# A change to a kernel

A Trainium2 kernel in Tile for eight cores. Each change is traced through the code before it is run; then its result is given, and at the end why.

## The inputs

From the reference program:

~~~python
kernel_name = 'mk_early_fusion_d1_tok_img256_r4_e97e09'
~~~

The reference program's inputs, by name, type and shape, before any split over the cores:

~~~text
x: bfloat16 [32, 1, 224, 224]
txt: bfloat16 [32, 32, 64]
L0_tok_W: bfloat16 [64, 64]
L0_tok_b: bfloat16 [64]
L0_attn_Wq: bfloat16 [64, 64]
L0_attn_bq: bfloat16 [64]
L0_attn_Wk: bfloat16 [64, 64]
L0_attn_bk: bfloat16 [64]
L0_attn_Wv: bfloat16 [64, 64]
L0_attn_bv: bfloat16 [64]
L0_ffn_router_w1: bfloat16 [64, 32]
L0_ffn_router_b1: bfloat16 [32]
L0_ffn_router_w2: bfloat16 [32, 6]
L0_ffn_router_b2: bfloat16 [6]
L0_ffn_expert_w1: bfloat16 [6, 64, 64]
L0_ffn_expert_b1: bfloat16 [6, 64]
L0_ffn_expert_w2: bfloat16 [6, 64, 64]
L0_ffn_expert_b2: bfloat16 [6, 64]
L0_ffn_expert_w3: bfloat16 [6, 64, 64]
L0_ffn_expert_b3: bfloat16 [6, 64]
~~~

## The kernel

This version passes the check below.

~~~python
import numpy as np
import ml_dtypes
from concourse import bass, mybir
from concourse.libnrt import PhysicalAddress, get_dma_mask_from_physical, logical_to_physical_core_id
F32 = mybir.dt.float32
BF = mybir.dt.bfloat16
ACTF = mybir.ActivationFunctionType
ALU = mybir.AluOpType
AX = mybir.AxisListType
I32 = mybir.dt.int32
ENG = mybir.EngineType
D = 64
NT = 7
TP = 117
TOK = NT * TP
TW = 832
NP = 480
EPS = 1e-5
BLK = ((0, 4), (4, 7))
N_RANKS = 8
T_A = (50.0 / 64.0) ** 8
T_C = (20.0 / 8.0) ** 2
def input_shard_spec():
    ax = ("core_a", "core_b", "hbm")
    return {"x": (ax, None, None, None), "txt": (ax, None, None)}
def _consts():
    eye = np.eye(128, dtype=np.float32)
    c = np.zeros((128, 256), np.float32)
    c[:64, 0:64] = c[:64, 64:128] = np.eye(64) - 1.0 / 64
    c[:64, 128:192] = c[:64, 192:256] = np.eye(64)
    one = np.zeros((128, 2), np.float32)
    one[:64, 0] = one[64:, 1] = 1.0 / 64
    tie = np.zeros((128, 12), np.float32)
    tie[96, :] = np.tile((5 - np.arange(6)) * 2e-6, 2)
    return np.concatenate([eye, c, one, tie, np.ones((128, 128))], axis=1).astype(ml_dtypes.bfloat16)
def _spread():
    m = np.zeros((128, 2, 3, 2, 64), np.float32)
    for h in range(2):
        for e in range(6):
            m[64 * h + e, h, e // 2, e % 2, :] = 1.0
    return m.reshape(128, 768).astype(ml_dtypes.bfloat16)
def _peers(arm):
    rank = arm.logical % N_RANKS
    base = arm.logical - rank
    phys = [logical_to_physical_core_id(base + r, arm.node_id_4) for r in range(N_RANKS)]
    dst = PhysicalAddress.from_phys(phys[0], node_id=arm.node_id_4)
    masks = [get_dma_mask_from_physical(p, phys[0]) for p in phys]
    return rank, dst, masks
def kernel(tc, ins, outs):
    nc = tc.nc
    out = outs[0]
    names = {k.replace("L0_", ""): v for k, v in ins.items()}
    act = nc.scalar.activation
    dve = nc.vector
    mm = nc.tensor.matmul
    with (
        tc.sbuf_pool(name="wts", bufs=1) as wp,
        tc.sbuf_pool(name="data", bufs=1) as dp,
        tc.sbuf_pool(name="small", bufs=2) as sp,
        tc.psum_pool(name="pss", bufs=2) as pss,
        tc.psum_pool(name="pso", bufs=1) as pso,
        tc.psum_pool(name="psb", bufs=2) as psb,
        tc.psum_pool(name="psa", bufs=1) as psa,
    ):
        turn = [0]
        def gps(name, tag="b"):
            if tag == "any":
                tag = "abbc"[turn[0] % 4]
                turn[0] += 1
            pool = pss if tag == "s" else psb if tag == "b" else psa
            return pool.tile([128, 512], F32, name=name, tag=tag)
        nc.scalar.preload_act_table_set("natural_log_exp_and_others")
        x_sb = dp.tile([112, 8 * 224], BF, name="x_sb")
        nc.sync.dma_start(
            out=x_sb[:],
            in_=names["x"][:, :, :, :].rearrange("b c (h p) w -> (b c h) (p w)", p=8),
        )
        cst = wp.tile([128, 526], BF, name="cst")
        ctab = nc.inline_tensor(_consts(), name="ctab")
        nc.scalar.dma_start(out=cst[:], in_=ctab[:, :])
        ident = cst[:, 0:128]
        Cm = cst[0:64, 128:192]
        CmD = cst[0:64, 128:256]
        I64 = cst[0:64, 0:64]
        I64D = cst[0:64, 256:384]
        mean1 = cst[:, 384:386]
        w_qkv = wp.tile([64, 5, 64], BF, name="w_qkv")
        for j in (3, 4):
            nc.scalar.dma_start(out=w_qkv[:, j, :], in_=names["tok_W"][:, :])
        WD = w_qkv[:, 3:5, :].rearrange("d a k -> d (a k)")
        txt_sb = dp.tile([128, 64], BF, name="txt_sb")
        nc.sync.dma_start(out=txt_sb[:], in_=names["txt"][:, :, :].rearrange("b n d -> (b n) d"))
        bcol = wp.tile([64, 3], BF, name="bcol")
        for j, n in enumerate(("tok_b", "attn_bv", "attn_bq")):
            nc.gpsimd.dma_start(out=bcol[:, j : j + 1], in_=names[n][:].unsqueeze(1))
        for j, n in enumerate(("attn_Wq", "attn_Wk", "attn_Wv")):
            nc.sync.dma_start(out=w_qkv[:, j, :], in_=names[n][:, :])
        Wq, Wk, Wv = (w_qkv[:, j, :] for j in range(3))
        bds = wp.tile([128, 5, 128], BF, name="bds")
        dve.memset(bds[:], 0.0)
        wcbd, wbd, cbd, abd, wr1 = (bds[:, j, :] for j in range(5))
        xpT = dp.tile([128, 2, TW], BF, name="xpT")
        dve.memset(xpT[:], 0.0)
        epst = wp.tile([128, 1], F32, name="epst")
        dve.memset(epst[:], EPS)
        xh = [dp.tile([128, TW], BF, name=f"xh{q}") for q in range(2)]
        sqs = [dp.tile([128, TW], BF, name=f"sq{q}") for q in range(2)]
        xc = [dp.tile([128, TW], BF, name=f"xc{q}") for q in range(2)]
        V = [dp.tile([128, NT, 2, 65], BF, name=f"V{q}") for q in range(2)]
        G = [dp.tile([128, 2, TOK], BF, name=f"G{q}") for q in range(2)]
        adj = dp.tile([128, TOK], BF, name="adj")
        nc.gpsimd.memset(adj[:], 0.0)
        xadd = dp.tile([128, 1], F32, name="xadd")
        nc.gpsimd.memset(xadd[:], 0.0)
        xk1 = dp.tile([128, TW], BF, name="xk1")
        wv2 = wp.tile([128, 128], BF, name="wv2")
        nc.gpsimd.memset(wv2[:], 0.0)
        for q in range(2):
            nc.gpsimd.memset(xh[q][:, TOK:TW], 0.0)
            nc.gpsimd.memset(xc[q][:, TOK:TW], 0.0)
            nc.gpsimd.memset(sqs[q][:, TOK:TW], 0.0)
            nc.gpsimd.memset(V[q][:, :, :, 64:65], 1.0)
            nc.gpsimd.memset(G[q][:], 0.0)
            if q == 0:
                w1raw = wp.tile([64, 416], BF, name="w1raw")
                nc.gpsimd.dma_start(
                    out=w1raw[:, 0:384].rearrange("d (e h) -> d e h", e=6),
                    in_=names["ffn_expert_w1"][:, :, :].rearrange("e d h -> d e h"),
                )
                nc.gpsimd.dma_start(out=w1raw[:, 384:416], in_=names["ffn_router_w1"][:, :])
        w1p = wp.tile([128, 2, 384], BF, name="w1p")
        nc.gpsimd.memset(w1p[:], 0.0)
        w2bd = wp.tile([128, 3, 128], BF, name="w2bd")
        nc.gpsimd.memset(w2bd[:], 0.0)
        wr2 = wp.tile([128, 12], BF, name="wr2")
        nc.gpsimd.memset(wr2[:], 0.0)
        b3bd = wp.tile([128, 2, 2, 64], BF, name="b3bd")
        nc.gpsimd.memset(b3bd[:], 0.0)
        b3r = wp.tile([128, 64], BF, name="b3r")
        nc.gpsimd.memset(b3r[:], 0.0)
        b2bd = wp.tile([128, 3, 130], BF, name="b2bd")
        nc.gpsimd.memset(b2bd[:], 0.0)
        w2v = names["ffn_expert_w2"][:, :, :].rearrange("(k s) h f -> s h k f", s=2)
        for s in range(2):
            nc.sync.dma_start(out=w2bd[64 * s : 64 * s + 64, :, 64 * s : 64 * s + 64], in_=w2v[s])
        w3 = wp.tile([128, 3, 64], BF, name="w3")
        nc.sync.dma_start(
            out=w3[:], in_=names["ffn_expert_w3"][:, :, :].rearrange("(k s) f o -> (s f) k o", s=2)
        )
        b12 = wp.tile([128, 6], BF, name="b12")
        for j, n in enumerate(("ffn_expert_b1", "ffn_expert_b2")):
            nc.gpsimd.dma_start(
                out=b12[:, 3 * j : 3 * j + 3],
                in_=names[n][:, :].rearrange("(k s) h -> (s h) k", s=2),
            )
        br1 = wp.tile([64, 1], BF, name="br1")
        for s in range(2):
            nc.sync.dma_start(out=wr2[32 * s : 32 * s + 32, 6 * s : 6 * s + 6], in_=names["ffn_router_w2"][:, :])
            nc.gpsimd.dma_start(out=br1[32 * s : 32 * s + 32, :], in_=names["ffn_router_b1"][:].unsqueeze(1))
            nc.sync.dma_start(out=b3r[64 * s : 64 * s + 6, :], in_=names["ffn_expert_b3"][:, :])
            nc.sync.dma_start(out=wr2[64:65, 6 * s : 6 * s + 6], in_=names["ffn_router_b2"][:].unsqueeze(0))
        nc.sync.dma_start(out=wr2[96:97, :], in_=ctab[96:97, 386:398])
        def per_block(shape, name, n=4):
            return [dp.tile(shape, BF, name=f"{name}{j}") for j in range(n)]
        P = per_block([128, NT, 2, NP], "P", 2)
        h2T = per_block([128, NP], "h2T")
        sq2 = per_block([128, NP], "sq2")
        xh2 = per_block([128, NP], "xh2")
        rh = per_block([128, NP], "rh")
        wT = per_block([128, NP], "wT")
        wt = per_block([128, 4, 2, 64], "wt")
        wbc = per_block([128, 2, 3, NP], "wbc", 2)
        h1 = per_block([128, 2, 3, NP], "h1")
        h2w = per_block([128, 2, 3, NP], "h2w")
        for j in range(4):
            lo, hi = BLK[j % 2]
            n = (hi - lo) * TP
            if j < 2:
                nc.gpsimd.memset(P[j][:, :, :, n : n + 12], 0.0)
            for t in (h2T, sq2, wT):
                nc.gpsimd.memset(t[j][:, n : n + 12], 0.0)
            nc.gpsimd.memset(h2w[j][:, :, :, n : n + 12], 0.0)
            nc.gpsimd.memset(rh[j][0:64, n : n + 12], 0.0)
            nc.gpsimd.memset(rh[j][64:97, :], 1.0)
            nc.gpsimd.memset(wt[j][:], 0.0)
        spread = wp.tile([128, 2, 3, 128], BF, name="spread")
        stab = nc.inline_tensor(_spread(), name="stab")
        nc.sync.dma_start(out=spread[:].rearrange("p h k c -> p (h k c)"), in_=stab[:, :])
        h2r = {g: dp.tile([128, 2, 3, NP], BF, name=f"h2r{g}") for g in (2, 3)}
        mine, every = [], []
        for q in range(2):
            for j, (lo, hi) in enumerate(BLK):
                mine.append(dp.tile([128, 2, (hi - lo) * 64], BF, name=f"mine{q}{j}"))
                every.append(dp.tile([128, N_RANKS, 2 * (hi - lo) * 64], BF, name=f"every{q}{j}"))
                nc.gpsimd.memset(mine[-1][96:128], 0.0)
        ps = gps("ps_w", "any")
        mm(ps[:, 0:64], lhsT=WD, rhs=Cm, start=True, stop=True)
        mm(ps[:, 64:128], lhsT=WD, rhs=I64, start=True, stop=True)
        mm(ps[:, 128:192], lhsT=CmD, rhs=I64, start=True, stop=True)
        for s in range(2):
            r = slice(64 * s, 64 * s + 64)
            dve.tensor_copy(out=bds[r, 0:3, r], in_=ps[r, 0:192].rearrange("p (a b) -> p a b", a=3))
        ps = gps("ps_b", "any")
        mm(ps[:, 0:1], lhsT=CmD, rhs=bcol[:, 0:1], start=True, stop=True)
        mm(ps[:, 1:2], lhsT=I64D, rhs=bcol[:, 0:1], start=True, stop=True)
        mm(ps[:, 2:3], lhsT=I64D, rhs=bcol[:, 0:1], start=True, stop=False)
        mm(ps[:, 2:3], lhsT=I64D, rhs=bcol[:, 1:2], start=False, stop=True)
        bias = wp.tile([128, 4], F32, name="bias")
        dve.tensor_copy(out=bias[:, 0:3], in_=ps[:, 0:3])
        def attn_weights():
            ps = gps("ps_a1", "s")
            mm(ps[0:64, 0:64], lhsT=Wq, rhs=I64, start=True, stop=True)
            mm(ps[0:64, 64:128], lhsT=Wk, rhs=Cm, start=True, stop=True)
            mm(ps[0:64, 128:192], lhsT=Wv, rhs=I64, start=True, stop=True)
            qkT = wp.tile([64, 3, 2, 64], BF, name="qkT")
            dve.tensor_copy(
                out=qkT[:],
                in_=ps[0:64, 0:192].rearrange("p (a b) -> p a b", a=3).unsqueeze(2).to_broadcast([64, 3, 2, 64]),
            )
            qD, kD, vD = (qkT[:, a].rearrange("p a b -> p (a b)") for a in range(3))
            ps = gps("ps_a2", "s")
            mm(ps[:, 0:64], lhsT=qD, rhs=qkT[:, 1, 0, :], start=True, stop=True)
            mm(ps[:, 64:65], lhsT=kD, rhs=bcol[:, 2:3], start=True, stop=True)
            mm(ps[:, 128:192], lhsT=vD, rhs=I64, start=True, stop=True)
            dve.tensor_scalar(bias[:, 3:4], ps[:, 64:65], 0.125, None, op0=ALU.mult)
            for s in range(2):
                r = slice(64 * s, 64 * s + 64)
                dve.tensor_scalar(abd[r, r], ps[r, 0:64], 0.125, None, op0=ALU.mult)
                dve.tensor_copy(out=wv2[r, r], in_=ps[r, 128:192])
            am = wp.tile([64, 3, 64], BF, name="am")
            dve.tensor_scalar(am[:, 0, :], ps[0:64, 0:64], 0.125, None, op0=ALU.mult)
            ps = gps("ps_n1", "s")
            mm(ps[0:64, 0:64], lhsT=am[:, 0, :], rhs=am[:, 0, :], start=True, stop=True)
            dve.tensor_copy(out=am[:, 1, :], in_=ps[0:64, 0:64])
            ps = gps("ps_n2", "s")
            mm(ps[0:64, 0:64], lhsT=am[:, 1, :], rhs=am[:, 1, :], start=True, stop=True)
            dve.tensor_copy(out=am[:, 2, :], in_=ps[0:64, 0:64])
            bsq = wp.tile([64, 64], F32, name="bsq")
            rr = wp.tile([64, 2], F32, name="rr")
            dve.tensor_tensor(out=bsq[:], in0=am[:, 2, :], in1=am[:, 2, :], op=ALU.mult)
            dve.tensor_reduce(out=rr[:, 0:1], in_=bsq[:], axis=AX.X, op=ALU.add)
            dve.tensor_tensor(out=rr[:, 1:2], in0=bias[0:64, 3:4], in1=bias[0:64, 3:4], op=ALU.mult)
            rb = wp.tile([64, 2], BF, name="rb")
            dve.tensor_copy(out=rb[:], in_=rr[:])
            ps = gps("ps_n3", "s")
            mm(ps[:, 0:2], lhsT=cst[0:64, 398:526], rhs=rb[:], start=True, stop=True)
            ok = wp.tile([1, 2], F32, name="ok")
            dve.tensor_scalar(ok[:, 0:1], ps[0:1, 0:1], T_A, None, op0=ALU.is_le)
            dve.tensor_scalar(ok[:, 1:2], ps[0:1, 1:2], T_C, None, op0=ALU.is_le)
            flag = wp.tile([1, 1], I32, name="flag")
            dve.tensor_tensor(out=flag[:], in0=ok[:, 0:1], in1=ok[:, 1:2], op=ALU.mult)
            return flag
        flag = attn_weights()
        idv = ident[0:112, 0:112].rearrange("k (q h c) -> k q h c", q=2, h=2)
        xv = x_sb[:].rearrange("k (p w c) -> k w p c", p=8, c=8)
        xw = dp.tile([112, 28, 64], BF, name="xw")
        xwv = xw[:].rearrange("k w (p c) -> k w p c", c=8)
        for q4 in range(4):
            sl = slice(7 * q4, 7 * q4 + 7)
            eng = (dve.tensor_copy, nc.scalar.copy, dve.tensor_copy, dve.tensor_copy)[q4]
            eng(out=xwv[:, sl], in_=xv[:, sl])
        for q4 in range(4):
            ps = gps("ps_t", "any")
            for i in range(NT):
                for h in range(2):
                    mm(
                        ps[64 * h : 64 * h + 64, 56 * i : 56 * i + 56], lhsT=xw[:, 7 * q4 + i, :],
                        rhs=idv[:, :, h, :], start=True, stop=True,
                    )
            ov = xpT[:, :, 0:TOK].rearrange("k q (i p) -> k i q p", p=TP)[:, :, :, 0:112]
            ov = ov.rearrange("k i q (p r) -> k i q p r", r=4)[:, :, :, :, q4]
            iv = ps[:, 0:392].rearrange("k (i q p) -> k i q p", i=7, q=2)
            if q4 % 2:
                dve.tensor_copy(out=ov, in_=iv)
            else:
                nc.scalar.copy(out=ov, in_=iv)
        ps = gps("ps_txt", "any")
        idt = ident.rearrange("k (q h c) -> k q h c", q=2, h=2)
        for h in range(2):
            mm(ps[64 * h : 64 * h + 64, 0:64], lhsT=txt_sb[:], rhs=idt[:, :, h, :], start=True, stop=True)
        pv = ps[:, 0:64].rearrange("k (q n) -> k q n", q=2)
        ov = xpT[:, :, 0:TOK].rearrange("k q (i p) -> k q p i", p=TP)
        for q in range(2):
            dve.tensor_scalar(
                ov[:, q, 112:116, :], pv[:, q, 0:28].rearrange("k (p i) -> k p i", i=7),
                bias[:, 1:2], None, op0=ALU.subtract,
            )
        dve.tensor_scalar(ov[:, :, 116, 0:4], pv[:, :, 28:32], bias[:, 1:2], None, op0=ALU.subtract)
        bf = wp.tile([128, 10], F32, name="bf")
        def ffn_weights():
            ps = gps("ps_f1")
            mm(ps[:, 0:416], lhsT=CmD, rhs=w1raw[:], start=True, stop=True)
            for s in range(2):
                r = slice(64 * s, 64 * s + 64)
                dve.tensor_copy(out=w1p[r, s, :], in_=ps[r, 0:384])
                dve.tensor_copy(out=wr1[r, 32 * s : 32 * s + 32], in_=ps[r, 384:416])
            nc.gpsimd.tensor_copy(out=bf[:, 0:3], in_=b12[:, 0:3])
            nc.gpsimd.tensor_scalar(bf[:, 3:6], b12[:, 3:6], -1.0, None, op0=ALU.mult)
            nc.gpsimd.tensor_copy(out=bf[0:64, 6:7], in_=br1[:])
            nc.gpsimd.tensor_copy(out=bf[:, 7:10], in_=b12[:, 3:6])
            yield
            for s in range(2):
                r = slice(64 * s, 64 * s + 64)
                for h in range(2):
                    nc.gpsimd.tensor_copy(out=b2bd[r, :, s + 64 * h], in_=b12[r, 3:6])
            b2f = b2bd[:].rearrange("p k c -> p (k c)")
            ps = gps("ps_b3")
            for k in range(3):
                mm(ps[:, 0:64], lhsT=b2f[:, 128 * k : 128 * k + 128], rhs=w3[:, k, :], start=(k == 0), stop=(k == 2))
            for h in range(2):
                r = slice(64 * h, 64 * h + 64)
                dve.tensor_tensor(out=b3bd[r, 0, h, :], in0=ps[r, 0:64], in1=b3r[r, :], op=ALU.add)
                nc.gpsimd.tensor_copy(out=b3bd[r, 1, h, :], in_=b3r[r, :])
            yield
        def embed(ps, q, j, wpatch, wtxt, more):
            lo, hi = BLK[j]
            src = xpT[:, q, lo * TP : hi * TP].rearrange("k (i p) -> k i p", p=TP)
            dst = ps[:, 0 : (hi - lo) * TP].rearrange("k (i p) -> k i p", p=TP)
            mm(dst[:, :, 0:112], lhsT=wpatch, rhs=src[:, :, 0:112], start=True, stop=False, skip_group_check=True)
            mm(dst[:, :, 112:TP], lhsT=wtxt, rhs=src[:, :, 112:TP], start=False, stop=not more, skip_group_check=True)
        def rstd_of(st, nt, pool=False):
            lnv = sp.tile([128, 14], F32, name="lnv", tag="lnv")
            act(lnv[0:TP, 0 : 2 * nt], st, ACTF.Ln, bias=epst[0:TP])
            rs = sp.tile([128, NT, 128], BF, name="rs", tag="rs")
            if pool:
                r1 = sp.tile([128, 14], F32, name="rs1", tag="rs1")
                act(r1[0:TP, 0 : 2 * nt], lnv[0:TP, 0 : 2 * nt], ACTF.Exp, scale=-0.5)
                nc.gpsimd.tensor_copy(
                    out=rs[0:TP, 0:nt, :].rearrange("k i (h d) -> k (i h) d", h=2),
                    in_=r1[0:TP, 0 : 2 * nt].unsqueeze(2).to_broadcast([TP, 2 * nt, 64]),
                )
                return rs
            act(
                rs[0:TP, 0:nt, :].rearrange("k i (h d) -> k (i h) d", h=2),
                lnv[0:TP, 0 : 2 * nt].unsqueeze(2).to_broadcast([TP, 2 * nt, 64]), ACTF.Exp, scale=-0.5,
            )
            return rs
        def bcast_mul(dst, src, rs, nt, tag):
            ps = gps("ps_bc", tag)
            for i in range(nt):
                mm(ps[:, i * TP : (i + 1) * TP], lhsT=rs[0:TP, i, :], rhs=ident[0:TP, 0:TP], start=True, stop=True)
            dve.tensor_tensor(out=dst, in0=src, in1=ps[:, 0 : nt * TP], op=ALU.mult)
        def cols(t, i):
            return t[:, i * TP : i * TP + (TP if i == 3 else 128)], TP if i == 3 else 128
        def prep(q):
            tag = "b" if q else "any"
            sq = sqs[q]
            rs = [None, None]
            for j, (lo, hi) in enumerate(BLK):
                sl = slice(lo * TP, hi * TP)
                ps = gps("ps_e", tag)
                embed(ps, q, j, wcbd, cbd, False)
                if q == 0 and j == 0:
                    act(xc[q][:, sl], ps[:, 0 : (hi - lo) * TP], ACTF.Identity, bias=bias[:, 0:1])
                else:
                    dve.tensor_scalar(xc[q][:, sl], ps[:, 0 : (hi - lo) * TP], bias[:, 0:1], None, op0=ALU.add)
                dve.tensor_tensor(out=sq[:, sl], in0=xc[q][:, sl], in1=xc[q][:, sl], op=ALU.mult)
                yield
            for j, (lo, hi) in enumerate(BLK):
                st = gps("ps_st", tag)
                for i in range(lo, hi):
                    lt, m = cols(sq, i)
                    mm(st[0:m, 2 * (i - lo) : 2 * (i - lo) + 2], lhsT=lt, rhs=mean1, start=True, stop=True)
                rs[j] = rstd_of(st[0:TP, 0 : 2 * (hi - lo)], hi - lo, q == 1)
                yield
            for j, (lo, hi) in enumerate(BLK):
                sl = slice(lo * TP, hi * TP)
                bcast_mul(xh[q][:, sl], xc[q][:, sl], rs[j], hi - lo, tag)
                if q == 1:
                    end = slice(lo * TP, hi * TP if j == 0 else TW)
                    nc.gpsimd.tensor_scalar(xk1[:, end], xh[q][:, end], xadd[:, 0:1], None, op0=ALU.add)
                yield
            for j, (lo, hi) in enumerate(BLK):
                sl = slice(lo * TP, hi * TP)
                ps = gps("ps_g", tag)
                n = (hi - lo) * TP
                mm(ps[:, 0:n], lhsT=abd, rhs=xh[q][:, sl], start=True, stop=True)
                if q == 0:
                    act(G[q][0:64, 0, sl], ps[0:64, 0:n], ACTF.Identity, bias=bias[0:64, 3:4])
                    dve.tensor_scalar(G[q][64:128, 1, sl], ps[64:128, 0:n], bias[64:128, 3:4], None, op0=ALU.add)
                else:
                    for h in range(2):
                        r = slice(64 * h, 64 * h + 64)
                        dve.scalar_tensor_tensor(
                            out=G[q][r, h, sl], in0=ps[r, 0:n], scalar=bias[r, 3:4], in1=adj[r, sl],
                            op0=ALU.add, op1=ALU.add,
                        )
                yield
        def values(q):
            tag = "b" if q else "any"
            for j, (lo, hi) in enumerate(BLK):
                ps = gps("ps_v", tag)
                for i in range(lo, hi):
                    lt, m = cols(xh[q], i)
                    mm(ps[0:m, 128 * (i - lo) : 128 * (i - lo) + 128], lhsT=lt, rhs=wv2[:], start=True, stop=True)
                dve.tensor_copy(
                    out=V[q][0:TP, lo:hi, :, 0:64],
                    in_=ps[0:TP, 0 : 128 * (hi - lo)].rearrange("k (i h d) -> k i h d", h=2, d=64),
                )
                yield
        def shift(q):
            for j, (lo, hi) in enumerate(BLK):
                mx = sp.tile([128, 4, 2, 2], F32, name="mx", tag="mx")
                for i in range(lo, hi):
                    for h in range(2):
                        for c, (a, b) in enumerate(BLK):
                            ps = gps("ps_m", "any")
                            mm(
                                ps[0:TP, 0 : (b - a) * TP], lhsT=G[q][:, h, i * TP : (i + 1) * TP],
                                rhs=xh[q][:, a * TP : b * TP], start=True, stop=True,
                            )
                            n = (b - a) * TP
                            keys = [(0, n)] if c == 0 else [(0, TP - 1), (TP, 2 * TP - 1), (2 * TP, 3 * TP - 1)]
                            for z, (u, v) in enumerate(keys):
                                t = mx[0:TP, i - lo, h, c : c + 1]
                                if z == 0:
                                    dve.tensor_reduce(out=t, in_=ps[0:TP, u:v], axis=AX.X, op=ALU.max)
                                else:
                                    t2 = sp.tile([128, 1], F32, name="t2", tag="t2")
                                    dve.tensor_reduce(out=t2[0:TP], in_=ps[0:TP, u:v], axis=AX.X, op=ALU.max)
                                    dve.tensor_tensor(out=t, in0=t, in1=t2[0:TP], op=ALU.max)
                m1 = sp.tile([128, 4, 2], F32, name="mxx", tag="mxx")
                dve.tensor_reduce(out=m1[0:TP, 0 : hi - lo], in_=mx[0:TP, 0 : hi - lo], axis=AX.X, op=ALU.max)
                mw = sp.tile([128, 4, 2, 64], BF, name="mw", tag="mw")
                dve.tensor_scalar(
                    mw[0:TP, 0 : hi - lo], m1[0:TP, 0 : hi - lo].unsqueeze(3).to_broadcast([TP, hi - lo, 2, 64]),
                    -1.0 / 64, None, op0=ALU.mult,
                )
                ps = gps("ps_mb", "any")
                for i in range(hi - lo):
                    mm(
                        ps[:, i * TP : (i + 1) * TP], lhsT=mw[0:TP, i].rearrange("k h d -> k (h d)"),
                        rhs=ident[0:TP, 0:TP], start=True, stop=True,
                    )
                dve.tensor_copy(out=adj[:, lo * TP : hi * TP], in_=ps[:, 0 : (hi - lo) * TP])
            if q == 0:
                for h in range(2):
                    r = slice(64 * h, 64 * h + 64)
                    dve.tensor_tensor(out=G[q][r, h, :], in0=G[q][r, h, :], in1=adj[r, :], op=ALU.add)
                dve.tensor_scalar(xh[q][:], xh[q][:], 1.0, None, op0=ALU.add)
                dve.memset(adj[:], 0.0)
            else:
                dve.memset(xadd[:], 1.0)
        def scores(q, j, ki):
            lo, hi = BLK[j]
            n = (hi - lo) * TP
            for h in range(2):
                S = gps("S", "s")
                mm(
                    S[:, 0:n], lhsT=(xk1 if q else xh[0])[:, ki * TP : ki * TP + 128], rhs=G[q][:, h, lo * TP : hi * TP],
                    start=True, stop=True,
                )
                act(P[j][0:TP, ki, h, 0:n], S[0:TP, 0:n], ACTF.Exp)
        def attend(q, j, ki, O):
            lo, hi = BLK[j]
            kn = TP if ki < 4 else TP - 1
            for h in range(2):
                for i in range(hi - lo):
                    mm(
                        O[:, h, 65 * i : 65 * i + 65], lhsT=P[j][0:kn, ki, h, i * TP : i * TP + 128],
                        rhs=V[q][0:kn, ki, h, :], start=(ki == 0 and i == 0), stop=(ki == NT - 1),
                        skip_group_check=True,
                    )
        def post(g, O):
            q, j = g // 2, g % 2
            lo, hi = BLK[j]
            nt = hi - lo
            n = nt * TP
            ov = O[0:TP, :, 0 : 65 * nt].rearrange("k h (i d) -> k i h d", d=65)
            rd = sp.tile([128, 4, 2], F32, name="rd", tag="rd")
            dve.reciprocal(rd[0:TP, 0:nt], ov[:, :, :, 64])
            ao = sp.tile([128, 4, 2, 64], BF, name="ao", tag="ao")
            dve.tensor_tensor(
                out=ao[0:TP, 0:nt], in0=ov[:, :, :, 0:64],
                in1=rd[0:TP, 0:nt].unsqueeze(3).to_broadcast([TP, nt, 2, 64]), op=ALU.mult,
            )
            yield
            ps = gps("ps_h", "a")
            embed(ps, q, j, wbd, ident, True)
            for i in range(nt):
                mm(
                    ps[:, i * TP : (i + 1) * TP], lhsT=ao[0:TP, i].rearrange("k h d -> k (h d)"),
                    rhs=ident[0:TP, 0:TP], start=False, stop=True, skip_group_check=True,
                )
            dve.tensor_scalar(h2T[g][:, 0:n], ps[:, 0:n], bias[:, 2:3], None, op0=ALU.add)
            yield
            ps = gps("ps_c", "a")
            mm(ps[:, 0:n], lhsT=cbd, rhs=h2T[g][:, 0:n], start=True, stop=True)
            act(sq2[g][:, 0:n], ps[:, 0:n], ACTF.Square)
            yield
            st = gps("ps_st2", "a")
            m = 2 * nt
            for i in range(nt):
                mm(st[:, 2 * i : 2 * i + 2], lhsT=sq2[g][:, i * TP : i * TP + 128], rhs=mean1, start=True, stop=True)
            rs = rstd_of(st[0:TP, 0:m], nt, g < 2)
            yield
            bcast_mul(xh2[g][:, 0:n], h2T[g][:, 0:n], rs, nt, "a")
            yield
            ps = gps("ps_r1", "c")
            mm(ps[:, 0:n], lhsT=wr1, rhs=xh2[g][:, 0:n], start=True, stop=True)
            dve.tensor_scalar(rh[g][0:64, 0:n], ps[0:64, 0:n], bf[0:64, 6:7], 0.0, op0=ALU.add, op1=ALU.max)
            yield
            ps = gps("ps_r2", "c")
            for i in range(nt):
                mm(ps[:, 12 * i : 12 * i + 12], lhsT=rh[g][0:97, i * TP : i * TP + 128], rhs=wr2[0:97, :], start=True, stop=True)
            l0 = ps[0:TP, 0 : 6 * m].rearrange("k (t e) -> k t e", e=6)
            def r3(nm):
                return sp.tile([128, 8, 6], F32, name=nm, tag=nm)[0:TP, 0:m]
            def r2(nm):
                return sp.tile([128, 8], F32, name=nm, tag=nm)[0:TP, 0:m]
            def bc6(ap):
                return ap.unsqueeze(2).to_broadcast([TP, m, 6])
            m1, l, ex, l2, m2 = r2("m1"), r3("l"), r3("ex"), r3("l2"), r2("m2")
            msk, s1, e2, s2 = r3("msk"), r2("s1"), r3("e2"), r2("s2")
            dve.tensor_reduce(out=m1, in_=l0, axis=AX.X, op=ALU.max)
            dve.tensor_tensor(out=l, in0=l0, in1=bc6(m1), op=ALU.subtract)
            act(ex, l, ACTF.Exp)
            dve.tensor_scalar(l2, l, 0.0, -1e30, op0=ALU.is_ge, op1=ALU.mult)
            dve.tensor_tensor(out=l2, in0=l2, in1=l, op=ALU.add)
            dve.tensor_reduce(out=m2, in_=l2, axis=AX.X, op=ALU.max)
            yield
            dve.tensor_tensor(out=msk, in0=l, in1=bc6(m2), op=ALU.is_ge)
            dve.tensor_reduce(out=s1, in_=ex, axis=AX.X, op=ALU.add)
            dve.reciprocal(s1, s1)
            dve.scalar_tensor_tensor(out=ex, in0=ex, scalar=-1.0, in1=bc6(s1), op0=ALU.add, op1=ALU.mult)
            act(e2, ex, ACTF.Exp)
            yield
            dve.tensor_tensor(out=e2, in0=e2, in1=msk, op=ALU.mult)
            dve.tensor_reduce(out=s2, in_=e2, axis=AX.X, op=ALU.add)
            dve.reciprocal(s2, s2)
            dve.tensor_tensor(
                out=wt[g][0:TP, 0:nt, :, 0:6], in0=e2.rearrange("k (i h) e -> k i h e", h=2),
                in1=s2.rearrange("k (i h) -> k i h", h=2).unsqueeze(3).to_broadcast([TP, nt, 2, 6]), op=ALU.mult,
            )
            yield
            ps = gps("ps_wt", "c")
            for i in range(nt):
                mm(
                    ps[:, i * TP : (i + 1) * TP], lhsT=wt[g][0:TP, i].rearrange("k h e -> k (h e)"),
                    rhs=ident[0:TP, 0:TP], start=True, stop=True,
                )
            dve.tensor_copy(out=wT[g][:, 0:n], in_=ps[:, 0:n])
            if g < 2:
                wd = tc.dram_tile([2, 6, n], BF, name=f"wd{g}")
                for h in range(2):
                    nc.sync.dma_start(out=wd[h], in_=wT[g][64 * h : 64 * h + 6, 0:n])
                for s in range(2):
                    src = wd[:].rearrange("h (k s) n -> s h k n", s=2)[s]
                    nc.sync.dma_start(out=wbc[g][64 * s : 64 * s + 64, :, :, 0:n], in_=src.partition_broadcast(64))
            yield
        def experts1(g):
            lo, hi = BLK[g % 2]
            n = (hi - lo) * TP
            tag = "s" if g == 3 else "b"
            for k in range(3):
                for h in range(2):
                    ps = gps("ps_f", tag)
                    mm(ps[:, 0:n], lhsT=w1p[:, h, 128 * k : 128 * k + 128], rhs=xh2[g][:, 0:n], start=True, stop=True)
                    if g == 0 or (g == 1 and h == 0):
                        dve.tensor_scalar(
                            h1[g][:, h, k, 0:n], ps[:, 0:n], bf[:, k : k + 1], 0.0, op0=ALU.add, op1=ALU.max
                        )
                    else:
                        act(h1[g][:, h, k, 0:n], ps[:, 0:n], ACTF.Relu, bias=bf[:, k : k + 1])
                yield
        def experts2(g):
            lo, hi = BLK[g % 2]
            n = (hi - lo) * TP
            tag = "s" if g == 3 else "b"
            for k in range(3):
                for h in range(2):
                    ps = gps("ps_f2", tag)
                    mm(ps[:, 0:n], lhsT=w2bd[:, k, :], rhs=h1[g][:, h, k, 0:n], start=True, stop=True)
                    act(h2r[g][:, h, k, 0:n], ps[:, 0:n], ACTF.Relu, bias=bf[:, 7 + k : 8 + k])
                yield
        def finish(g):
            q, j = g // 2, g % 2
            lo, hi = BLK[j]
            nt = hi - lo
            n = nt * TP
            for k in range(3):
                for h in range(2):
                    ps = gps("ps_f2")
                    if g < 2:
                        mm(ps[:, 0:n], lhsT=w2bd[:, k, :], rhs=h1[g][:, h, k, 0:n], start=True, stop=True)
                        dve.scalar_tensor_tensor(
                            out=h2w[g][:, h, k, 0:n], in0=ps[:, 0:n], scalar=bf[:, 3 + k : 4 + k],
                            in1=wbc[g][:, h, k, 0:n], op0=ALU.max, op1=ALU.mult,
                        )
                    else:
                        mm(ps[:, 0:n], lhsT=spread[:, h, k, :], rhs=wT[g][:, 0:n], start=True, stop=True)
                        dve.tensor_tensor(
                            out=h2w[g][:, h, k, 0:n], in0=h2r[g][:, h, k, 0:n], in1=ps[:, 0:n], op=ALU.mult
                        )
                    yield
            Y = gps("Y")
            for i in range(nt):
                o = Y[:, 128 * i : 128 * i + 128]
                sl = slice(i * TP, i * TP + 128)
                mm(o, lhsT=h2T[g][:, sl], rhs=ident, start=(i == 0), stop=False, skip_group_check=True)
                mm(o, lhsT=wT[g][:, sl], rhs=b3bd[:, g // 2].rearrange("p h d -> p (h d)"), start=False, stop=False, skip_group_check=True)
                for h in range(2):
                    for k in range(3):
                        mm(
                            o[:, 64 * h : 64 * h + 64], lhsT=h2w[g][:, h, k, sl], rhs=w3[:, k, :],
                            start=False, stop=(k == 2), skip_group_check=True,
                        )
            act(
                mine[g][0:TP].rearrange("p h (i d) -> p i h d", d=64),
                Y[0:TP, 0 : 128 * nt].rearrange("p (i h d) -> p i h d", h=2, d=64), ACTF.Copy,
            )
            yield
        spid = nc.sync.partition_id()
        def send_all():
            for arm in tc.SwitchCoreId([ENG.Pool], n=256):
                rank, dst, masks = _peers(arm)
                for g in range(4):
                    cc.remote_dma(
                        every[g][:, rank, :], mine[g][:].rearrange("p h f -> p (h f)"), remote_sem=cc.sems[g],
                        pid=dst.pnc, routing_id=dst.rid, dma_engine_mask=masks[rank],
                    )
                if rank == 0:
                    for g in range(4):
                        cc.wait_inc(cc.sems[g], sum(m.bit_count() for m in masks), acquire=[every[g][:]])
        def store_all():
            ov = out[:, :, :].rearrange("(r a) t d -> r a (t d)", a=4)
            for case in tc.Switch({ENG.SP: spid}, n=N_RANKS):
                if case != 0:
                    continue
                for g in range(4):
                    q, j = g // 2, g % 2
                    lo, hi = BLK[j]
                    pn = TP if j == 0 else TP - 1
                    w = 64 * (hi - lo)
                    for h in range(2):
                        base = ov[:, 2 * q + h, :]
                        o = bass.AP(
                            tensor=base.tensor, offset=base.offset + 64 * lo,
                            ap=[[448, pn], [4 * 816 * 64, N_RANKS], [1, w]],
                        )
                        nc.sync.dma_start(out=o, in_=every[g][0:pn, :, h * w : h * w + w])
        def run(gen, steps):
            for _ in range(steps):
                if next(gen, "end") == "end":
                    return
        def chain(*gens):
            for g in gens:
                yield from g
        with tc.manual_schedule(engines={ENG.SP}):
            with tc.collective(
                replica_groups=[list(range(N_RANKS))], shared_outs=[e[:] for e in every], sems=4
            ) as cc:
                for _ in prep(0):
                    pass
                unsafe = nc.values_load(flag[:], min_val=0, max_val=1) < 1
                with tc.If(unsafe, preferred_fallthrough_block=False):
                    shift(0)
                    for _ in prep(1):
                        pass
                    shift(1)
                for _ in values(0):
                    pass
                lead = chain(prep(1), values(1), ffn_weights())
                for g in range(4):
                    q, j = g // 2, g % 2
                    O = pso.tile([128, 2, 512], F32, name="O", tag="o")
                    for ki in range(NT):
                        scores(q, j, ki)
                        attend(q, j, ki, O)
                        run(lead, 2)
                    lead = chain(lead, post(g, O), experts1(g))
                    if g > 1:
                        lead = chain(lead, experts2(g))
                    if g > 0:
                        lead = chain(lead, finish(g - 1))
                    run(lead, 100)
                for _ in finish(3):
                    pass
                send_all()
            store_all()
~~~

## The check

Each version is built for the chip and then run in the instruction-level simulator with its race detector on. The run must end, and the outputs must be finite and agree with the reference within bounds. A version can fail by a data race, a semaphore race, a deadlock, NaN or inf, wrong values, a read of memory that it has not written, or a refusal by the build. The simulator fills memory that was never written with NaN and refuses most reads of bytes that still belong to an earlier tile. Tile gives a tile its slot at its first write; tiles of one tag take their slots in the order in which the code first writes them, while other ready work may be reordered; a deadlock over slots is found when the kernel is built.

## Change 1, to the kernel above

~~~diff
--- before.py
+++ after.py
@@ -321,7 +321,7 @@
         def rstd_of(st, nt, pool=False):
             lnv = sp.tile([128, 14], F32, name="lnv", tag="lnv")
             act(lnv[0:TP, 0 : 2 * nt], st, ACTF.Ln, bias=epst[0:TP])
-            rs = sp.tile([128, NT, 128], BF, name="rs", tag="rs")
+            rs = sp.tile([128, 4, 128], BF, name="rs", tag="rs", bufs=5)
             if pool:
                 r1 = sp.tile([128, 14], F32, name="rs1", tag="rs1")
                 act(r1[0:TP, 0 : 2 * nt], lnv[0:TP, 0 : 2 * nt], ACTF.Exp, scale=-0.5)
@@ -342,10 +342,11 @@
             dve.tensor_tensor(out=dst, in0=src, in1=ps[:, 0 : nt * TP], op=ALU.mult)
         def cols(t, i):
             return t[:, i * TP : i * TP + (TP if i == 3 else 128)], TP if i == 3 else 128
+        rss = [[None, None], [None, None]]
         def prep(q):
             tag = "b" if q else "any"
             sq = sqs[q]
-            rs = [None, None]
+            rs = rss[q]
             for j, (lo, hi) in enumerate(BLK):
                 sl = slice(lo * TP, hi * TP)
                 ps = gps("ps_e", tag)
@@ -361,8 +362,11 @@
                 for i in range(lo, hi):
                     lt, m = cols(sq, i)
                     mm(st[0:m, 2 * (i - lo) : 2 * (i - lo) + 2], lhsT=lt, rhs=mean1, start=True, stop=True)
-                rs[j] = rstd_of(st[0:TP, 0 : 2 * (hi - lo)], hi - lo, q == 1)
+                rs[j] = rstd_of(st[0:TP, 0 : 2 * (hi - lo)], hi - lo)
                 yield
+        def project(q):
+            tag = "b" if q else "any"
+            rs = rss[q]
             for j, (lo, hi) in enumerate(BLK):
                 sl = slice(lo * TP, hi * TP)
                 bcast_mul(xh[q][:, sl], xc[q][:, sl], rs[j], hi - lo, tag)
@@ -650,17 +654,21 @@
             with tc.collective(
                 replica_groups=[list(range(N_RANKS))], shared_outs=[e[:] for e in every], sems=4
             ) as cc:
-                for _ in prep(0):
-                    pass
+                p0, p1, fw = chain(prep(0), project(0)), prep(1), ffn_weights()
+                for n0, n1 in ((4, 0), (1, 2), (1, 0), (2, 2)):
+                    run(p0, n0)
+                    run(p1, n1)
+                run(p1, 9)
+                run(fw, 1)
                 unsafe = nc.values_load(flag[:], min_val=0, max_val=1) < 1
                 with tc.If(unsafe, preferred_fallthrough_block=False):
                     shift(0)
-                    for _ in prep(1):
+                    for _ in project(1):
                         pass
                     shift(1)
                 for _ in values(0):
                     pass
-                lead = chain(prep(1), values(1), ffn_weights())
+                lead = chain(project(1), values(1), fw)
                 for g in range(4):
                     q, j = g // 2, g % 2
                     O = pso.tile([128, 2, 512], F32, name="O", tag="o")
~~~

### Trace

1. The diff, hunk by hunk.
 - `rstd_of`: the `rs` tile goes from `[128, NT, 128]` to `[128, 4, 128]`, with `bufs=5` in place of the pool's 2. This touches SBUF pool `small`, tag `rs`.
 - `rss` is new. `prep(q)` now stores into `rss[q]`.
 - `prep` loses its third argument `q == 1`, so ACT writes `rs` for q=1, and `prep` ends after the statistics.
 - `project(q)` is new. It holds the old normalise and G halves, with PSUM tags "any" (q=0) and "b" (q=1).
 - Main body: `p0`, `p1` and `fw` are interleaved before the `If`. The `If` calls `project(1)`, and `lead` starts with `project(1)`, `values(1)` and the remainder of `fw`.

2. Does the new `rs` shape hold every access? Calls pass nt = hi-lo, which is 4 or 3 for `BLK = ((0, 4), (4, 7))`. In `post`, nt is also 4 or 3. The writer covers `rs[0:TP, 0:nt, :]`, and `bcast_mul` reads `rs[0:TP, i, :]` for i < nt. The largest i is 3 and the tile has 4 rows, so every byte read was written.

3. Is there space? The `rs` tag was 2*7*128*2 = 3584 B per partition and becomes 5*4*128*2 = 5120 B, a growth of 1536 B. The total, with small tiles rounded to 32 B:
 - inputs and early weights (`x_sb`, `cst`, `w_qkv`, `txt_sb`, `bcol`, `bds`, `xpT`, `epst`): 10080;
 - `xh`, `sqs`, `xc`: 9984; `V`: 3648; `G`: 6592; `adj`, `xadd`, `xk1`, `wv2`: 3616;
 - `w1raw` to `br1`: 5056;
 - `P`: 26880; the five [128, NP] families: 19200; `wt`: 4096; `wbc`: 11520;
 - `h1` and `h2w`: 46080; `spread`: 1536; `h2r`: 11520; `mine`: 3584; `every`: 28672;
 - `bias`, `qkT`, `am`, `bsq` and scraps: 1600; `xw`: 3584; `bf`: 64.
 These sum to 197312. The `small` pool without `rs` is about 6848: `mw` 2048, `ao` 2048, the five [128,8,6] tags 1920, the rest 832. With 5120 the total is 209280 B. The Trainium skill's SBUF page gives 224 KiB less 16 KiB of descriptor scratch, or 212992 B. About 3.7 KB is left, so the pool fits unless the builder reserves more, which the printed lines do not show.

4. Do the step counts finish the generators? `prep(0)` yields 2 times after embed and 2 after statistics. `project(0)` yields 2 after `bcast_mul` and 2 after G.
 - (4,0): `p0` completes all of `prep(0)` through its fourth yield, so `rss[0]` is filled.
 - (1,2): `p0` enters `project(0)` and does `xh[0]` block 0. `p1` does both embeds.
 - (1,0): `xh[0]` block 1.
 - (2,2): G[0] blocks 0 and 1. `p1` then does both statistics, filling `rss[1]`.
 `p0` has taken 4+1+1+2 = 8 steps, equal to its 4+4 yields, with no code after the last one. `run(p1, 9)` meets "end". Both `xh[0]` and `G[0]` are therefore emitted whole before `shift(0)` and `values(0)`.

5. Is `rss[q]` looked up too early? `rs = rss[q]` inside `project` binds the list, and a generator body runs only at its first `next`. `project(0)` indexes `rs[0]` after the fourth step stored both entries. `project(1)` is first advanced in the `If`, or in `lead`, both after `run(p1, 9)`. No `None` reaches `bcast_mul`.

6. Can the five `rs` slots deadlock or be overwritten? First writes follow code order: q0 block 0, q0 block 1, q1 block 0, q1 block 1, then `post(0)`: five tiles, five slots. `post(1)` is the sixth and needs q0 block 0, whose last reader is `project(0)`, already emitted. `post(2)` needs q0 block 1, likewise finished. `post(3)` needs q1 block 0, last read by `project(1)` in `lead`, emitted during g=0. No release waits on a later `rs` write. The two reads of `rss[1]`, in the `If` and in `lead`, both precede that reuse.

7. Could the PSUM tags lock? Tag "b" has two banks. Interleaved users are `ps_e` and `ps_st` of q=1 and the "any" turns of q=0. Each is filled by matmuls and drained by its own next ACT or DVE instructions before another tile is requested in code order. `ps_bc` needs an `rs` tile that an earlier emitted `ps_st` produced. The new `ps_f1` is drained by four DVE copies. No bank holder waits on a later holder. `lnv`, two slots, is read by the Exp that directly follows.

8. Is moving `run(fw, 1)` before the `If` fed? It reads `w1raw`, `b12` and `br1`, loaded by DMAs above, and `CmD` from `cst`. It writes `w1p` and `wr1`, zeroed above, and `bf`, a tile created before `ffn_weights`. The Pool copies touch SBUF only, which suits the rule that GpSimd has no PSUM access. The second half, `b2bd` and `b3bd`, follows in `lead`.

9. Does `lead` still finish in time? It has 4 + 2 + 1 = 7 yields, and g=0 offers 7*2 = 14 steps. `run` returns on "end", and chaining an exhausted generator yields nothing. `V[1]`, `G[1]` and `xk1` exist before g=2.

10. What of the taken branch? Formerly `prep(1)` computed `xc[1]` and the statistics there. Neither depends on `adj`, `xadd` or `xh`: `embed` reads `xpT`, weights and `bias`, none altered by `shift`. `project(1)` in the branch uses `adj` = 0 after `shift(0)` and builds the `xh[1]` and `G[1]` that `shift(1)` reads. Afterwards `project(1)` rebuilds `xh[1]` from `xc[1]`, `xk1` with `xadd` = 1 and `G[1]` with the new `adj`. Both paths keep their values.

11. Is the ACT form for q=1 legal and equal? It is the non-pool branch: Exp from SBUF fp32 `lnv` with a broadcast read into bf16 SBUF. The removed pair rounded fp32 to bf16 in a Pool copy, so the value is the same up to that one rounding. Both Ln and Exp lie in `natural_log_exp_and_others`. `rs1` is still used by `post` for g < 2.

12. Weighing. The riskiest new access is the twofold read of `rss[1]`, across the `If` and again in `lead`. It is closed by `bufs=5` together with the order in step 6. The remaining doubts are the SBUF margin of about 3.7 KB and the builder's handling of tiles held across the `If`. No fault was found on any printed line, so a pass is expected.

Verdict before the run: it passes the check (chance of passing: 88 in 100).

### Result

The version passed the check.

## Why change 1 passed

A near version deadlocked:

~~~text
concourse.bass_interp.DeadlockException: Deadlock detected!
Tile rs_720 (needed by I-509, BassTileConditionalBlock from kernel.py::660) is waiting for a slot of tag 'rs' (without tag= or offset=, a tile's tag is its name) of pool 'small' (bufs=2); all of that tag's slots are held by rs_475, rs_483.
If the tiles on a line above must be live at the same time, raise bufs= for their tag or give some of them another tag.
Core 0, ins I-942, InstMatmult from kernel.py::395 deadlocked waiting for instruction I-701, InstTensorScalarPtr from kernel.py::440 to complete in instruction I-942
[cut]
~~~

From that version to this one:

~~~diff
--- before.py
+++ after.py
@@ -322,5 +322,5 @@
             lnv = sp.tile([128, 14], F32, name="lnv", tag="lnv")
             act(lnv[0:TP, 0 : 2 * nt], st, ACTF.Ln, bias=epst[0:TP])
-            rs = sp.tile([128, NT, 128], BF, name="rs", tag="rs")
+            rs = sp.tile([128, 4, 128], BF, name="rs", tag="rs", bufs=5)
             if pool:
                 r1 = sp.tile([128, 14], F32, name="rs1", tag="rs1")
@@ -343,8 +343,9 @@
         def cols(t, i):
             return t[:, i * TP : i * TP + (TP if i == 3 else 128)], TP if i == 3 else 128
+        rss = [[None, None], [None, None]]
         def prep(q):
             tag = "b" if q else "any"
             sq = sqs[q]
-            rs = [None, None]
+            rs = rss[q]
             for j, (lo, hi) in enumerate(BLK):
                 sl = slice(lo * TP, hi * TP)
@@ -364,4 +365,7 @@
                 rs[j] = rstd_of(st[0:TP, 0 : 2 * (hi - lo)], hi - lo)
                 yield
+        def project(q):
+            tag = "b" if q else "any"
+            rs = rss[q]
             for j, (lo, hi) in enumerate(BLK):
                 sl = slice(lo * TP, hi * TP)
@@ -651,19 +655,19 @@
                 replica_groups=[list(range(N_RANKS))], shared_outs=[e[:] for e in every], sems=4
             ) as cc:
-                p0, p1, fw = prep(0), prep(1), ffn_weights()
+                p0, p1, fw = chain(prep(0), project(0)), prep(1), ffn_weights()
                 for n0, n1 in ((4, 0), (1, 2), (1, 0), (2, 2)):
                     run(p0, n0)
                     run(p1, n1)
-                run(p0, 9)
+                run(p1, 9)
                 run(fw, 1)
                 unsafe = nc.values_load(flag[:], min_val=0, max_val=1) < 1
                 with tc.If(unsafe, preferred_fallthrough_block=False):
                     shift(0)
-                    for _ in prep(1):
+                    for _ in project(1):
                         pass
                     shift(1)
                 for _ in values(0):
                     pass
-                lead = chain(p1, values(1), fw)
+                lead = chain(project(1), values(1), fw)
                 for g in range(4):
                     q, j = g // 2, g % 2
~~~

The risky place is the `If`. The statistics of q=1 are taken before it, and their `rs` tiles are read again after it by `lead`, so two slots of tag `rs` stay held across the block.

In the near version `run(p1, ...)` had likewise filled the two tiles of q=1, and `lead = chain(p1, values(1), fw)` read them only after the `If`. Inside it, `for _ in prep(1):` called `rstd_of` afresh. The message says rs_720, needed by the conditional block I-509, waits for a slot of tag 'rs' (bufs=2), all held by rs_475 and rs_483. Those are the two q=1 tiles: tiles of one tag are first written in code order, and these two are the last `rs` tiles written before the block. Their release needs readers placed after the block, so the block could not get its slot. The rule is the message's: tiles live at the same time need that many slots.

Here `for _ in project(1):` writes no `rs` tile. It reads `rs = rss[q]`, which `prep(1)` filled, and `lead` reads the same tiles again. `bufs=5` adds room: the two of q=0, two of q=1 and one of `post(0)` fit without reuse. By the slot count either edit alone would free the block; neither was tried alone (not run).

`xh[1]`, `xk1` and `G[1]` are still rebuilt after `shift(1)` by the second `project(1)`, so the taken branch keeps its values by the code.

On a chip. No chip run of this version is shown, and a pass in the simulator leaves that open.

The trace in hindsight. Step 6 decided it: it counted the `rs` slots, the reuse order and both reads of `rss[1]`. It did not say outright that the `If` no longer writes any `rs` tile, which by the slot count is enough by itself; step 12 credits only `bufs=5` and the order.

Step 3: "bias, qkT, am, bsq and scraps: 1600" is 1568 (32+768+384+256+4*32). So 197312 should be 197280, and "209280 B" should be 209248 B, leaving about 3,600 B below about 212,800. Two smaller slips change nothing: in step 1 it is the call of `rstd_of` inside `prep` that loses its third argument, and in step 10 `embed` does not read `bias`; `prep` adds it afterwards.

The result settles both doubts of step 12: the build found space, and it accepted tiles held across the `If`. Step 3's doubt about unseen reservations is settled the same way.

To carry over. When part of a computation is hoisted above a conditional block and its tiles are read after the block, count the slots of that tag still held there and check whether code inside the block first-writes another tile of the same tag.
